# A change to a kernel

A Trainium2 kernel in raw Bass. Each change is traced through the code before it is run; then its result is given, and at the end why.

## The inputs

From the reference program:

~~~python
kernel_name = 'mk_decoder_preln_d1_seqx_r8_c8e0a4'
~~~

The reference program's inputs, by name, type and shape:

~~~text
x: float32 [32, 128, 128]
ctx_768: float32 [32, 128, 96]
L0_attn_Wh: float32 [128, 128]
L0_attn_bh: float32 [128]
L0_attn_Wq: float32 [128, 128]
L0_attn_bq: float32 [128]
L0_attn_Wk: float32 [128, 128]
L0_attn_bk: float32 [128]
L0_attn_Wv: float32 [128, 128]
L0_attn_bv: float32 [128]
L0_attn_beta: float32 [128]
L0_attn_ln_w: float32 [128]
L0_attn_ln_b: float32 [128]
L0_attn_Wo: float32 [128, 128]
L0_attn_bo: float32 [128]
L0_xattn_Wq: float32 [128, 1024]
L0_xattn_Wk: float32 [96, 1024]
L0_xattn_Wv: float32 [96, 1024]
L0_xattn_Wo: float32 [1024, 128]
L0_xattn_bo: float32 [128]
L0_ffn_gate_w: float32 [128, 8]
L0_ffn_sh_gate: float32 [128, 256]
L0_ffn_sh_up: float32 [128, 256]
L0_ffn_sh_down: float32 [256, 128]
L0_ffn_rt_gate: float32 [8, 128, 256]
L0_ffn_rt_up: float32 [8, 128, 256]
L0_ffn_rt_down: float32 [8, 256, 128]
~~~

## The kernel

This version passes the check below. Parts that the changes do not touch are left out, as marked.

~~~python
from contextlib import ExitStack
import concourse.bass as bass
from concourse import mybir
F32 = mybir.dt.float32
F32R = mybir.dt.float32r
BF16 = mybir.dt.bfloat16
I32 = mybir.dt.int32
ALU = mybir.AluOpType
ACT = mybir.ActivationFunctionType
AX = mybir.AxisListType
P = 128
class Ring:
# ... lines 13 to 16 left out
    def add(self, name, engine):
        self.index[name] = len(self.order)
        self.nth.append(self.engine.count(engine) + 1)
        self.order.append(name)
        self.engine.append(engine)
# ... lines 22 to 25 left out
    def freed(self, name):
        k = self.index[name]
        return self.emptied[self.engine[k]], self.nth[k]
# ... lines 29 to 36 left out
def decoder_layer(nc, x, ctx_in, Wh, bh, Wq, bq, Wk, bk, Wv, bv, beta, ln_w, ln_b, Wo, bo,
                  XWq, XWk, XWv, XWo, Xbo, gate_w, sh_gate, sh_up, sh_down, rt_gate, rt_up, rt_down,
                  r_scratch, routed, out):
    B, S, D = x.shape
    DE = ctx_in.shape[2]
    INNER = XWq.shape[1]
    DH = 64
    XH = INNER // DH
    AH = 16
    E, _, I = rt_gate.shape
    GB = 4
    NG = B // GB
    NC = 4
    NK = INNER // P
    EPS = 1e-5
# ... lines 52 to 59 left out
    with ctx:
        def sb(name, shape, dt=F32):
            return ctx.enter_context(nc.sbuf_tensor(name, shape, dt))
        def sem(name):
            return ctx.enter_context(nc.semaphore(name))
# ... lines 65 to 69 left out
        wo = sb("wo", [P, D])
        bq_col = sb("bq_col", [P, 1])
        b_hkv = sb("b_hkv", [P, 3 * D])
        beta_bc = sb("beta_bc", [P, D])
        lnw_bc = sb("lnw_bc", [P, D])
        lnb_bc = sb("lnb_bc", [P, D])
        bo_bc = sb("bo_bc", [P, D])
        xbo_bc = sb("xbo_bc", [P, D])
        xwq_hi = sb("xwq_hi", [P, INNER], F32R)
        xwq_lo = sb("xwq_lo", [P, INNER], F32R)
        xwk_hi = sb("xwk_hi", [DE, INNER], F32R)
        xwk_lo = sb("xwk_lo", [DE, INNER], F32R)
        xwv_hi = sb("xwv_hi", [DE, INNER], F32R)
        xwv_lo = sb("xwv_lo", [DE, INNER], F32R)
        xwo = sb("xwo", [P, NK, D])
        xin = sb("xin", [P, 2, GB, D])
# ... lines 86 to 91 left out
        xn = sb("xn", [P, GB, D])
        xnT = sb("xnT", [P, GB * S])
        qsT = sb("qsT", [P, GB * S])
        hkv = sb("hkv", [P, GB, 3 * D + AH])
        kvm = sb("kvm", [P, GB, KVW])
        rden1 = sb("rden1", [P, GB, AH])
        attn = sb("attn", [P, GB, D])
        hw = sb("hw", [P, GB, D])
# ... lines 100 to 105 stand in the diff
        rstd = sb("rstd", [P, 3, GB])
        qT = sb("qT", [P, 2, NK, 2 * S])
        kT = sb("kT", [P, 2, NK, 2 * S])
# ... lines 109 to 115 left out
        gate = sb("gate", [P, E])
        sh_gu = sb("sh_gu", [P, 2 * I])
        sh_dn = sb("sh_dn", [P, I // P, D])
        before = sb("before", [P, P], BF16)
# ... lines 120 to 123 left out
        st3 = sb("st3", [P, GB, 6])
        mv3 = sb("mv3", [P, 2, GB, 2])
        var3 = sb("var3", [P, GB])
# ... lines 127 to 149 left out
        part = sb("part", [1, E, E])
# ... lines 151 to 159 left out
        rawq = prob[:, 0, 0:INNER]
        rawk = prob[0:DE, 0, INNER:2 * INNER]
        rawv = prob[0:DE, 1, 0:INNER]
# ... lines 163 to 174 left out
        act4T = carve(2, I)
        yo = probT[:, 0, 0:RING * D].rearrange("p (a b) -> p a b", a=RING)
        bank = [ctx.enter_context(nc.psum_tensor(f"bank{i}", [P, 512], F32)) for i in range(8)]
# ... lines 178 to 183 stand in the diff
        wr_in = sem("routed_weights_landed")
        x_in = [sem("x_landed_even"), sem("x_landed_odd")]
        c_in = [sem("ctx_landed_even"), sem("ctx_landed_odd")]
        consts = sem("constants_ready")
# ... lines 188 to 194 stand in the diff
        k_sig = sem("k_sigmoid")
        hi_in = [sem("ctxT_high_part"), sem("x1T_high_part")]
        gate_in = sem("gate_terms")
        x1_in = sem("x1_ready")
        x1b_in = sem("x1_and_bias_ready")
        chain = sem("dve_chain")
        s_ready = sem("scores_ready")
        max_done = sem("row_max_done")
        exp_done = sem("exp_done")
# ... lines 204 to 210 stand in the diff
        oh_in = sem("onehot_ready")
        tanh_in = sem("gate_tanh")
        act_in = sem("ffn_activation")
# ... lines 214 to 231 left out
        at_copied = sem("activation_turned_copied")
        dn_ready = sem("down_ready")
        y_done = sem("y_done")
# ... lines 235 to 261 stand in the diff
                    "turn gated": [(10, "act")], "output": [(11, "dve")], "turn context": [(13, "dve")],
                    "turn x1": [(12, "dve")]}
        F_BANKS = {"turn h": [("h", "act")], "logits": [("l", "dve")],
# ... lines 265 to 273 stand in the diff
            for b in range(NC):
                if live(n):
                    r1.add(("T", n, b), "act")
# ... lines 277 to 283 stand in the diff
                    r1.add(("out", n - 1), "dve")
                if b == 2 and live(n):
                    r1.add(("PV", n, 0), "act")
                for g, step in steps_at(PE_S1, S1_AT, n, b):
                    for u, engine in S1_BANKS[step]:
                        r2.add((g, u), engine)
                for g, step in steps_at(PE_F, F_AT, n, b):
# ... lines 291 to 297 stand in the diff
        @block.sync
        def _(sp):
            def load_x(g):
                sp.dma_start(xin[:, g % 2], x[GB * g:GB * g + GB].rearrange("b s d -> s b d"))\
                    .then_inc(x_in[g % 2], 16)
# ... lines 303 to 322 stand in the diff
            sp.dma_start(sh_dn[:], sh_down.rearrange("(k p) n -> p k n", p=P)).then_inc(wm_in, 16)
            sp.wait_ge(consts, CONSTS)
            sp.dma_start(routed[E * REGION:E * REGION + P, :], blank[:]).then_inc(blank_in, 16)
            for g in range(2, NG):
                sp.wait_ge(x1_in, g - 1)
                load_x(g)
                sp.wait_ge(*r2.made((g - 2, 13)))
                load_ctx(g)
            sp.wait_ge(s_ready, 4 * B)
            gu_v = rt_gu.rearrange("p (e c) -> p e c", e=E)
            sp.dma_start(gu_v[:, :, 0:I], rt_gate.rearrange("e h i -> h e i")).then_inc(wr_in, 16)
            sp.dma_start(gu_v[:, :, I:], rt_up.rearrange("e h i -> h e i")).then_inc(wr_in, 16)
            sp.dma_start(rt_dn.rearrange("p (k n) -> p k n", n=D),
                         rt_down.rearrange("e (k p) n -> p (e k) n", p=P)).then_inc(wr_in, 16)
            sp.wait_ge(table, 1)
            for e in range(E):
                tail = sp.value_load(tail_i[0:1, e:e + 1], min_val=e * REGION, max_val=e * REGION + TOKENS)
                sp.dma_start(routed[bass.ds(tail, P), :], blank[:]).then_inc(blank_in, 16)
            sp.wait_ge(blank_in, 16 * (E + 1))
            sp.wait_ge(routed_in[0], 16 * B // 2)
            sp.wait_ge(routed_in[1], 16 * B // 2)
            sp.wait_ge(table, TABLE_CHAIN)
            for j in range(TILES):
                if j >= RING:
                    sp.wait_ge(out_in[j % RING], 16 * (j // RING))
                first_row = sp.value_load(row_tab[0:1, j:j + 1], min_val=0, max_val=E * REGION)
                sp.dma_start(rec[:, j % RING, :], routed[bass.ds(first_row, P), :]).then_inc(rec_in[j % RING], 16)
        @block.gpsimd
# ... lines 351 to 369 stand in the diff
                    nc.gpsimd.tensor_tensor(hb[:], hkv[:, :, 0:D], spread(lnb_bc[:], 1, GB), ALU.mult)\
                        .then_inc(gate_in, 1)
                if step == "rstd of attention":
                    rstd_of(1, g)
                if step == "rstd of x1":
                    rstd_of(2, g)
                if step == "residual":
# ... lines 377 to 390 stand in the diff
                        pool.wait_ge(routed_in[g % 2], 16 * GB * (g // 2))
                    pool.wait_ge(score_in, g + 1)
                    nc.gpsimd.tensor_tensor(record[:, g % 2, :, 0:D], h3[:], spread(score[:, 1], 2, D), ALU.mult)\
# ... lines 394 to 405 left out
            def norm_probs(m, c):
# ... lines 407 to 409 left out
                nc.gpsimd.tensor_tensor(view, view, spread(rden[:, m % 2, c * NC:(c + 1) * NC], 2, S), ALU.mult)\
                    .then_inc(norm_done, 1)
            nc.gpsimd.memset(neg_half[:], -0.5).then_inc(consts, 1)
            nc.gpsimd.memset(ident[:], 0.0).then_inc(consts, 1)
            pool.wait_ge(consts, 2)
# ... lines 415 to 431 stand in the diff
            pool.wait_ge(consts, CONSTS_S1 + 1)
            nc.gpsimd.affine_select(out=before[:], in_=before[:], compare_op=ALU.is_gt, fill=0.0, base=0,
                                    pattern=[[1, P]], channel_multiplier=-1).then_inc(consts, 1)
            nc.gpsimd.memset(ones16[:], 1.0).then_inc(consts, 1)
            ramp = dict(channel_multiplier=0, allow_small_or_imprecise_dtypes=True)
            nc.gpsimd.iota(expert_m[:], [[0, GB], [1, E]], base=-E, **ramp).then_inc(consts, 1)
            nc.gpsimd.iota(next_row[:], [[REGION, E]], base=0, **ramp).then_inc(consts, 1)
            nc.gpsimd.memset(blank[:, 0:2 * D], 0.0).then_inc(consts, 1)
            nc.gpsimd.iota(blank[:, 2 * D:].bitcast(I32), [[0, 1]], base=TOKENS, channel_multiplier=1)\
                .then_inc(consts, 1)
            s1(0, "rstd of attention")
            nc.gpsimd.iota(region[:], [[REGION, E]], base=0, **ramp).then_inc(consts, 1)
            nc.gpsimd.iota(steps[:], [[0, E], [P, TOKENS // P]], base=0, **ramp).then_inc(consts, 1)
            nc.gpsimd.iota(tile_no[:], [[1, TILES], [0, E]], base=0, **ramp).then_inc(consts, 1)
            nc.gpsimd.iota(tile_off[:], [[P, TILES]], base=0, **ramp).then_inc(consts, 1)
            nc.gpsimd.memset(upto[:], 1.0).then_inc(consts, 1)
# ... lines 448 to 454 stand in the diff
                        norm_probs(n, 2)
                        norm_probs(n, 3)
                    if b == 2 and live(n + 1):
                        norm_probs(n + 1, 0)
                        norm_probs(n + 1, 1)
                    for g, step in steps_at(POOL_S1, S1_AT, n, b):
                        if g > 0 or step not in EARLY:
                            s1(g, step)
                    for g, step in steps_at(POOL_F, F_AT, n, b):
# ... lines 464 to 474 left out
        def _(dve):
            linked = [0]
            def link(ins):
                ins.then_inc(chain, 1)
                linked[0] += 1
                dve.wait_ge(chain, linked[0])
            def stats_of(k, src):
                for b in range(GB):
                    last = nc.vector.bn_stats(stats[:, k, b, :], src[:, b, :])
# ... lines 484 to 490 stand in the diff
            def s1(g, step):
# ... lines 492 to 497 stand in the diff
                        if u == 1 and g > 0:
                            dve.wait_ge(gate_in, g)
                        nc.vector.tensor_tensor(hkv[:, u - 1, 0:3 * D], ps[:, 0:3 * D], b_hkv[:], ALU.add)\
                            .then_inc(r2.emptied["dve"], 1)
                if step == "mask":
                    for u in (6, 7):
                        ps = made(r2, (g, u))
                        for j in range(2):
                            last = nc.vector.tensor_tensor(kvm[:, 2 * (u - 6) + j, :],
                                                           ps[:, j * KVW:(j + 1) * KVW], head_mask[:], ALU.mult)
                        last.then_inc(r2.emptied["dve"], 1)
                if step == "attention":
                    for u in (8, 9):
# ... lines 511 to 513 left out
                        link(nc.vector.reciprocal(rden1[:, b0:b0 + 2, :], v[:, :, D:KVW]))
                        for j in range(2):
                            last = nc.vector.tensor_tensor(
                                attn[:, b0 + j, :].rearrange("p (m h) -> p m h", h=AH),
                                v[:, j, 0:D].rearrange("p (m h) -> p m h", h=AH),
                                spread(rden1[:, b0 + j, :], 1, D // AH), ALU.mult)
                        last.then_inc(r2.emptied["dve"], 1)
                    dve.wait_ge(*r2.freed((g, 9)))
                    stats_of(1, attn)
                if step == "gating, first half":
                    dve.wait_ge(stat_in[1], g + 1)
                    dve.wait_ge(gate_in, g + 1)
                    for b in range(GB):
                        last = nc.vector.scalar_tensor_tensor(out=attn[:, b, :], in0=attn[:, b, :],
                                                              scalar=mv[:, 1, b, 0:1], in1=hw[:, b, :],
                                                              op0=ALU.subtract, op1=ALU.mult)
                    link(last)
                if step == "gating, second half":
                    dve.wait_ge(rstd_in[1], g + 1)
                    for b in range(GB):
                        last = nc.vector.scalar_tensor_tensor(out=attn[:, b, :], in0=attn[:, b, :],
                                                              scalar=rstd[:, 1, b:b + 1], in1=hb[:, b, :],
                                                              op0=ALU.mult, op1=ALU.add)
                    last.then_inc(normed[1], 1)
                if step == "x1":
# ... lines 539 to 544 stand in the diff
                    dve.wait_ge(*r2.freed((g, 11)))
                    nc.vector.scalar_tensor_tensor(out=x1[:], in0=x1[:], scalar=0.0, in1=xin[:, g % 2],
# ... lines 547 to 552 stand in the diff
                    nc.vector.tensor_tensor(ctxT_lo[:, g % 2], ps[0:DE, :], ctxT_hi[:, g % 2].bitcast(F32),
                                            ALU.subtract).then_inc(r2.emptied["dve"], 1)
                if step == "x1^T low":
                    ps = made(r2, (g, 12))
                    dve.wait_ge(hi_in[1], g + 1)
                    nc.vector.tensor_tensor(xn2T_lo[:, g % 2], ps[:], xn2T_hi[:, g % 2].bitcast(F32),
                                            ALU.subtract).then_inc(r2.emptied["dve"], 1)
            def ffn(g, step):
                if step == "normalise":
                    dve.wait_ge(rstd3_in, g + 1)
                    for b in range(GB):
                        last = nc.vector.tensor_scalar(h3[:, b, :], x2[:, g % 2, b, :], mv3[:, g % 2, b, 0:1],
                                                       rstd3[:, b:b + 1], ALU.subtract, ALU.mult)
                    last.then_inc(h3_in, 1)
                if step == "route":
# ... lines 568 to 573 left out
                    dve.wait_ge(*r2.freed((g, "l")))
                    link(nc.vector.tensor_tensor(found[:], found[:], expert_m[:], ALU.mult))
                    link(nc.vector.tensor_reduce(pick[:], found[:], AX.X, ALU.min))
                    nc.vector.tensor_tensor(onehot[:], expert_m[:], spread(pick[:], 2, E), ALU.is_equal)\
                        .then_inc(oh_in, 1)
                if step in ("activate 0", "activate 1"):
# ... lines 580 to 582 left out
                    nc.vector.scalar_tensor_tensor(out=act3[:, k, :], in0=tanh3[:], scalar=1.0, in1=gps[:],
                                                   op0=ALU.add, op1=ALU.mult).then_inc(r2.emptied["dve"], 1)
                    ups = made(r2, (g, f"u{k}"))
                    dve.wait_ge(*r2.freed((g, f"g{k}")))
                    nc.vector.scalar_tensor_tensor(out=act3[:, k, :], in0=act3[:, k, :], scalar=0.5, in1=ups[:],
                                                   op0=ALU.mult, op1=ALU.mult).then_inc(r2.emptied["dve"], 1)
                if step == "rows":
# ... lines 590 to 597 left out
                    link(nc.vector.tensor_tensor(rank[:], rank[:], onehot[:], ALU.mult))
                    link(nc.vector.tensor_reduce(row_f[:], rank[:], AX.X, ALU.add))
# ... lines 600 to 602 left out
                if step == "shared":
# ... lines 604 to 606 left out
                    nc.vector.tensor_tensor(record[:, g % 2, :, D:2 * D], ps[:].rearrange("p (b n) -> p b n", n=D),
                                            x2[:, g % 2], ALU.add).then_inc(r2.emptied["dve"], 1)
                    dve.wait_ge(*r2.freed((g, "d")))
# ... lines 610 to 619 left out
            def empty_qk(part, pair, i):
                ps = made(r1, (part, pair, i))
                dst = qT if part == "q" else kT
                nc.vector.tensor_copy(dst[:, pair % 2, 2 * i:2 * i + 2, :],
                                      ps[:].rearrange("p (k n) -> p k n", k=2)).then_inc(r1.emptied["dve"], 1)
            def empty_v(m, half):
                ps = made(r1, ("v", m, half))
                nc.vector.tensor_copy(V[:, m % 2, half * 512:(half + 1) * 512], ps[:])\
                    .then_inc(r1.emptied["dve"], 1)
            def residual(m):
                g, b = m // GB, m % GB
                ps = made(r1, ("out", m))
                dve.wait_ge(x1b_in, g + 1)
                nc.vector.tensor_tensor(x2[:, g % 2, b, :], ps[:, 0:D], x1b[:, g % 3, b, :], ALU.add)\
# ... lines 634 to 640 stand in the diff
                    ins.then_inc(table, 1)
                    count[0] += 1
                    dve.wait_ge(table, count[0])
                next_link(nc.vector.tensor_tensor(cnt[:], next_row[0:1, :], region[:], ALU.subtract))
                next_link(nc.vector.tensor_tensor(over[:], spread(cnt[:], 2, TOKENS // P), steps[:], ALU.is_gt))
                next_link(nc.vector.tensor_reduce(ntiles[:], over[:], AX.X, ALU.add))
                next_link(nc.vector.tensor_tensor(part[:], spread(ntiles[:], 1, E), upto[:], ALU.mult))
                next_link(nc.vector.tensor_reduce(tiles_to[:], part[:], AX.X, ALU.add))
                next_link(nc.vector.tensor_tensor(passed[:], spread(tiles_to[:], 1, TILES), tile_no[:], ALU.is_le))
                next_link(nc.vector.tensor_reduce(t_expert[:], passed[:], AX.X, ALU.add))
                next_link(nc.vector.tensor_tensor(before_t[:], passed[:], spread(ntiles[:], 1, TILES), ALU.mult))
                next_link(nc.vector.tensor_reduce(t_first[:], before_t[:], AX.X, ALU.add))
                next_link(nc.vector.scalar_tensor_tensor(out=t_row[:], in0=t_first[:], scalar=-float(P),
                                                         in1=tile_off[:], op0=ALU.mult, op1=ALU.add))
                next_link(nc.vector.scalar_tensor_tensor(out=t_row[:], in0=t_expert[:], scalar=float(REGION),
                                                         in1=t_row[:], op0=ALU.mult, op1=ALU.add))
# ... lines 657 to 659 left out
            for n in range(FIRST, LAST + 1):
                for b in range(NC):
# ... lines 662 to 664 left out
                        reciprocal(n + 1, 0)
                    if b % 2 == 0 and live(n + 1):
                        row_max(n + 1, b)
# ... lines 668 to 692 stand in the diff
                        if g == 0 and step == "route":
                            dve.wait_ge(consts, CONSTS)
                        ffn(g, step)
                        if g == NG - 1 and step == "rows":
                            dve.wait_ge(*r2.freed((g, "k")))
                            nc.vector.tensor_copy(tail_i[:], next_row[0:1, :]).then_inc(table, 1)
                            tile_table()
            def activate(j):
# ... lines 701 to 704 left out
                nc.vector.scalar_tensor_tensor(out=act4[:, j % 2], in0=tanh4[:, j % 2], scalar=1.0, in1=ps[:, 0:I],
                                               op0=ALU.add, op1=ALU.mult).then_inc(act_half, 1)
                dve.wait_ge(act_half, j + 1)
                nc.vector.scalar_tensor_tensor(out=act4[:, j % 2], in0=act4[:, j % 2], scalar=0.5,
                                               in1=ps[:, I:2 * I], op0=ALU.mult, op1=ALU.mult)\
                    .then_inc(act_done, 1)
            def finish(j):
# ... lines 712 to 714 left out
                nc.vector.tensor_tensor(yo[:, j % RING, :], bank[6 + j % 2][:, 0:D], rec[:, j % RING, D:2 * D],
                                        ALU.add).then_inc(y_done, 1)
# ... lines 717 to 722 left out
        def _(act):
# ... lines 724 to 726 left out
            def s1(g, step):
                if step == "copy x^T":
                    nc.scalar.copy(xnT[:], made(r2, (g, 0))[:]).then_inc(r2.emptied["act"], 1)
                if step == "sigmoids":
                    ps = made(r2, (g, 5))
                    if g == 0:
                        act.wait_ge(w_in, 16 * 5)
                    nc.scalar.activation(qsT[:], ps[:], ACT.Sigmoid, bias=bq_col[:]).then_inc(r2.emptied["act"], 1)
                    act.wait_ge(*r2.freed((g, 4)))
                    nc.scalar.activation(hkv[:, :, D:2 * D], hkv[:, :, D:2 * D], ACT.Sigmoid).then_inc(k_sig, 1)
                if step == "copy gated^T":
                    nc.scalar.copy(gT[:], made(r2, (g, 10))[:]).then_inc(r2.emptied["act"], 1)
                if step == "context high":
                    nc.scalar.copy(ctxT_hi[:, g % 2], made(r2, (g, 13))[0:DE, :]).then_inc(hi_in[0], 1)
                if step == "x1^T high":
                    nc.scalar.copy(xn2T_hi[:, g % 2], made(r2, (g, 12))[:]).then_inc(hi_in[1], 1)
            def ffn(g, step):
                if step == "copy h^T":
                    nc.scalar.copy(h3T[:], made(r2, (g, "h"))[:]).then_inc(r2.emptied["act"], 1)
# ... lines 746 to 760 left out
            def empty_T(m, c):
                nc.scalar.copy(probT[:, m % 2, c * 512:(c + 1) * 512], made(r1, ("T", m, c))[:])\
                    .then_inc(r1.emptied["act"], 1)
            def empty_PV(m, j):
                nc.scalar.copy(oT[:, m % 2, j * 512:(j + 1) * 512], made(r1, ("PV", m, j))[:])\
                    .then_inc(r1.emptied["act"], 1)
            def empty_qk(part, pair, i):
                ps = made(r1, (part, pair, i))
                dst = qT if part == "q" else kT
                nc.scalar.copy(dst[:, pair % 2, 2 * i:2 * i + 2, :],
                               ps[:].rearrange("p (k n) -> p k n", k=2)).then_inc(r1.emptied["act"], 1)
            bc = lambda v: v.partition_broadcast(P)
            act.dma_start(b_hkv[:, 0:D], bc(bh)).then_inc(wb_in, 16)
# ... lines 774 to 806 stand in the diff
                if j < TILES:
                    act.wait_ge(ft_ready, j + 1)
                    nc.scalar.copy(recT[:, j % 2], bank[j % 2][:, 0:P]).then_inc(ft_copied, 1)
# ... lines 810 to 815 left out
                if 0 <= j - 2 < TILES:
# ... lines 817 to 819 left out
                    nc.scalar.copy(act4T[:, j % 2], bank[4 + j % 2][:, 0:I]).then_inc(at_copied, 1)
        @block.tensor
        def _(pe):
            def claim(ring, name):
                tenant = ring.tenant(name)
                if tenant is not None:
                    pe.wait_ge(*ring.freed(tenant))
                return ring.bank(name)
            def turned(g, u, src, wide=D):
                ps = claim(r2, (g, u))
                for b in range(GB):
                    last = pe.transpose(ps[0:wide, b * S:(b + 1) * S], src[:, b, 0:wide], ident[:])
                last.then_inc(r2.ready, 1)
            def s1(g, step):
                if step == "turn x":
                    pe.wait_ge(normed[0], g + 1)
                    turned(g, 0, xn)
                if step in ("project first pair", "project second pair"):
                    pe.wait_ge(*r2.freed((g, 0)))
                    for u in ((1, 2) if step == "project first pair" else (3, 4)):
# ... lines 840 to 844 left out
                if step == "k^T v":
# ... lines 846 to 853 left out
                if step == "q k^T v":
                    for u in (8, 9):
                        ps = claim(r2, (g, u))
                        pe.wait_ge(*r2.freed((g, u - 2)))
# ... lines 858 to 862 left out
                if step == "turn gated":
                    pe.wait_ge(normed[1], g + 1)
                    turned(g, 10, attn)
                if step == "output":
# ... lines 867 to 873 stand in the diff
                    last.then_inc(r2.ready, 1)
                if step == "turn context":
                    pe.wait_ge(c_in[g % 2], 16 * (g // 2 + 1))
# ... lines 877 to 883 stand in the diff
                    turned(g, "h", h3)
                if step == "logits":
                    ps = claim(r2, (g, "l"))
                    pe.wait_ge(*r2.freed((g, "h")))
                    if g == 0:
                        pe.wait_ge(wm_in, 16 * 4)
                    for b in range(GB):
                        last = pe.matmul(ps[:, b * E:(b + 1) * E], h3T[:, b * S:(b + 1) * S], gate[:],
                                         start=True, stop=True)
                    last.then_inc(r2.ready, 1)
                if step in ("gate and up 0", "gate and up 1"):
# ... lines 895 to 911 left out
                if step == "down":
                    ps = claim(r2, (g, "d"))
                    pe.wait_ge(*r2.freed((g, "u1")))
                    for b in range(GB):
                        for k in range(I // P):
                            last = pe.matmul(ps[:, b * D:(b + 1) * D], act3[:, k, b * S:(b + 1) * S], sh_dn[:, k, :],
                                             start=(k == 0), stop=(k == I // P - 1))
                    last.then_inc(r2.ready, 1)
# ... lines 920 to 927 stand in the diff
                    for half in range(2):
                        rows = slice(DH * half, DH * half + DH)
                        last = pe.matmul(bank[half][:, i * S:(i + 1) * S], qT[rows, pair % 2, 4 * j + i, cols],
                                         kT[rows, pair % 2, 4 * j + i, cols], start=True, stop=True)
                        if i == 3:
                            last.then_inc(s_ready, 1)
            def turn_probs(m, c):
                ps = claim(r1, ("T", m, c))
# ... lines 936 to 939 left out
                last.then_inc(r1.ready, 1)
            def prob_v(m, j):
                ps = claim(r1, ("PV", m, j))
                pe.wait_ge(*r1.freed(("v", m, j)))
                pe.wait_ge(*r1.freed(("T", m, 2 * j + 1)))
# ... lines 945 to 948 left out
                                         V[:, m % 2, h * DH:(h + 1) * DH], probT[:, m % 2, p * S:(p + 1) * S],
                                         start=True, stop=True)
                last.then_inc(r1.ready, 1)
# ... lines 952 to 957 stand in the diff
                last.then_inc(r1.ready, 1)
            def product3(ps, w_hi_, w_lo_, t_hi, t_lo):
# ... lines 960 to 962 left out
            def make_qk(part, pair, i):
                ps = claim(r1, (part, pair, i))
                g = pair // 2
                cols = slice((pair % 2) * 2 * S, (pair % 2) * 2 * S + 2 * S)
# ... lines 967 to 973 stand in the diff
                    if part == "q":
                        last = product3(dst, xwq_hi[:, w], xwq_lo[:, w], xn2T_hi[:, g % 2, cols],
                                        xn2T_lo[:, g % 2, cols])
                    else:
                        last = product3(dst, xwk_hi[:, w], xwk_lo[:, w], ctxT_hi[:, g % 2, cols],
                                        ctxT_lo[:, g % 2, cols])
                last.then_inc(r1.ready, 1)
            def make_v(m, half):
                ps = claim(r1, ("v", m, half))
                g, b = m // GB, m % GB
                keys, cols = slice(b * S, (b + 1) * S), slice(half * 512, (half + 1) * 512)
                if m == 0:
                    pe.wait_ge(w_lo, 3)
                product3(ps[:], ctxT_hi[:, g % 2, keys], ctxT_lo[:, g % 2, keys], xwv_hi[:, cols], xwv_lo[:, cols])\
                    .then_inc(r1.ready, 1)
            pe.wait_ge(consts, CONSTS_FIRST)
            for n in range(FIRST, LAST + 1):
                for b in range(NC):
# ... lines 992 to 997 left out
                    if qk_of(n, b):
                        make_qk(*qk_of(n, b))
# ... lines 1000 to 1005 left out
                    for g, step in steps_at(PE_S1, S1_AT, n, b):
                        if g == 0 and step == "project first pair":
# ... lines 1008 to 1013 left out
            pe.wait_ge(*r2.freed((NG - 1, "d")))
# ... lines 1015 to 1069 left out
~~~

## The check

Each version is built for the chip and then run in the instruction-level simulator with its race detector on. The run must end, and the outputs must be finite and agree with the reference within bounds. A version can fail by a data race, a semaphore race, a deadlock, NaN or inf, wrong values, a read of memory that it has not written, or a refusal by the build. The simulator fills memory that was never written with NaN and refuses most reads of bytes that still belong to an earlier tile.

## Change 1, to the kernel above

~~~diff
--- before.py
+++ after.py
@@ -100,6 +100,7 @@
         hb = sb("hb", [P, GB, D])
         gT = sb("gT", [P, GB * S])
         x1 = sb("x1", [P, GB, D])
+        x1n = sb("x1n", [P, GB, D])
         stats = sb("stats", [P, 3, GB, 6])
         mv = sb("mv", [P, 3, GB, 2])
         var_eps = sb("var_eps", [P, 3, GB])
@@ -178,6 +179,7 @@
         w_in = sem("s1_weights_landed")
         wx_in = [sem("cross_q_weights_landed"), sem("cross_k_weights_landed"), sem("cross_v_weights_landed")]
         wo_in = sem("output_weights_landed")
+        xwo_in = sem("cross_output_weights_landed")
         wb_in = sem("bias_rows_landed")
         wl_in = sem("norm_and_output_rows_landed")
         wm_in = sem("ffn_weights_landed")
@@ -188,7 +190,6 @@
         w_hi = sem("cross_weights_high_part")
         w_lo = sem("cross_weights_low_part")
         stat_in = [sem("stats_of_x"), sem("stats_of_attention"), sem("stats_of_x1")]
-        eps_in = [sem("var_of_x"), sem("var_of_attention"), sem("var_of_x1")]
         rstd_in = [sem("rstd_of_x"), sem("rstd_of_attention"), sem("rstd_of_x1")]
         centred = [sem("x_centred"), sem("x1_centred")]
         normed = [sem("x_normalised"), sem("attention_gated"), sem("x1_normalised")]
@@ -204,7 +205,6 @@
         rec_done = sem("reciprocal_done")
         norm_done = sem("probabilities_normalised")
         x2_in = sem("x2_statistics")
-        eps3 = sem("ffn_var")
         rstd3_in = sem("ffn_rstd")
         h3_in = sem("ffn_normalised")
         top_in = sem("top_logit")
@@ -235,27 +235,29 @@
         r1 = Ring(bank[2:6], sem("r1_made"), {"act": sem("r1_emptied_act"), "dve": sem("r1_emptied_dve")})
         r2 = Ring(bank[6:8], sem("r2_made"), {"act": sem("r2_emptied_act"), "dve": sem("r2_emptied_dve")})
         FIRST, LAST = -7, B + GB
-        S1_AT = [-7, -5] + [GB * g - 7 for g in range(2, NG)]
+        S1_AT = [FIRST] + [GB * g - 6 for g in range(1, NG)]
         F_AT = [GB * g + GB for g in range(NG)]
         PE_S1 = {(0, 2): "turn x", (0, 3): "project first pair", (1, 0): "project second pair",
                  (1, 1): "project q", (1, 2): "k^T v", (1, 3): "q k^T v", (2, 2): "turn gated",
-                 (2, 3): "output", (3, 0): "turn context", (3, 2): "turn x1"}
+                 (2, 0): "turn context", (2, 3): "output", (3, 2): "turn x1"}
         ACT_S1 = {(0, 2): "copy x^T", (1, 1): "sigmoids", (2, 2): "copy gated^T",
-                  (3, 0): "context high", (3, 2): "x1^T high"}
+                  (2, 0): "context high", (3, 2): "x1^T high"}
         DVE_S1 = {(0, 0): "stats of x", (0, 3): "first pair", (1, 0): "second pair", (1, 2): "mask",
                   (1, 3): "attention", (2, 0): "gating, first half", (2, 1): "gating, second half",
-                  (2, 3): "x1", (3, 0): "context low", (3, 2): "x1^T low"}
+                  (2, 2): "context low", (2, 3): "x1", (3, 2): "x1^T low"}
         POOL_S1 = {(0, 0): "rstd of x", (0, 1): "normalise x", (1, 1): "gate terms",
-                   (1, 3): "rstd of attention", (2, 3): "rstd of x1", (3, 0): "residual",
-                   (3, 1): "normalise x1"}
+                   (1, 3): "rstd of attention", (2, 3): "rstd of x1", (3, 0): "normalise x1",
+                   (3, 1): "residual"}
         PE_F = {(1, 0): "turn h", (1, 1): "logits", (1, 2): "gate and up 0", (1, 3): "rank",
                 (3, 0): "gate and up 1", (4, 1): "down"}
         ACT_F = {(1, 0): "copy h^T", (1, 1): "score", (1, 2): "tanh 0", (3, 0): "tanh 1"}
         DVE_F = {(0, 3): "normalise", (1, 1): "route", (1, 2): "activate 0", (1, 3): "rows",
                  (3, 0): "activate 1", (4, 1): "shared"}
         POOL_F = {(0, 2): "rstd", (2, 0): "record", (4, 2): "scatter"}
+        MOVED = {(1, "stats of x"): (-4, 3), (1, "rstd of x"): (-4, 2), (1, "normalise x"): (-4, 3)}
         def steps_at(table_, starts, n, b):
-            return [(g, table_[n - a, b]) for g, a in enumerate(starts) if (n - a, b) in table_]
+            return [(g, step) for g, a in enumerate(starts) for at, step in table_.items()
+                    if MOVED.get((g, step), (a + at[0], at[1])) == (n, b)]
         S1_BANKS = {"turn x": [(0, "act")], "project first pair": [(1, "dve"), (2, "dve")],
                     "project second pair": [(3, "dve"), (4, "dve")], "project q": [(5, "act")],
                     "k^T v": [(6, "dve"), (7, "dve")], "q k^T v": [(8, "dve"), (9, "dve")],
@@ -265,9 +267,13 @@
                    "gate and up 0": [("g0", "dve"), ("u0", "dve")], "rank": [("k", "dve")],
                    "gate and up 1": [("g1", "dve"), ("u1", "dve")], "down": [("d", "dve")]}
         def qk_of(n, i):
-            part = "q" if n % 2 else "k"
+            if n == -4:
+                return "k", 0, i
+            part = "k" if n % 2 else "q"
             pair = (n + 3) // 2 if n % 2 else (n + 2) // 2
-            return (part, pair, i) if 0 <= pair < B // 2 else None
+            return (part, pair, i) if (part == "k") <= pair < B // 2 else None
+        def qk_engine(n, i):
+            return "act" if i % 2 or n == -4 else "dve"
         def live(m):
             return 0 <= m < B
         for n in range(FIRST, LAST + 1):
@@ -277,7 +283,7 @@
                 if b % 2 and live(n + 1):
                     r1.add(("v", n + 1, b // 2), "dve")
                 if qk_of(n, b):
-                    r1.add(qk_of(n, b), "act" if b % 2 else "dve")
+                    r1.add(qk_of(n, b), qk_engine(n, b))
                 if b == 0 and live(n - 1):
                     r1.add(("PV", n - 1, 1), "act")
                 if b == 1 and live(n - 1):
@@ -291,7 +297,8 @@
                     for u, engine in F_BANKS[step]:
                         r2.add((g, u), engine)
         CONSTS_FIRST = 3
-        CONSTS_S1 = CONSTS_FIRST + 2 + D // AH + 1
+        CONSTS_BIAS = CONSTS_FIRST + 3
+        CONSTS_S1 = CONSTS_BIAS + D // AH
         CONSTS = CONSTS_S1 + 13
         TABLE_CHAIN = 14
         block = ctx.enter_context(nc.Block())
@@ -303,20 +310,25 @@
             def load_ctx(g):
                 sp.dma_start(ctx_nat[:, g % 2], ctx_in[GB * g:GB * g + GB].rearrange("b s d -> s b d"))\
                     .then_inc(c_in[g % 2], 16)
+            bc = lambda v: v.partition_broadcast(P)
             load_x(0)
             sp.dma_start(wkvh[:, 0:D], Wh).then_inc(w_in, 16)
             sp.dma_start(wkvh[:, D:2 * D], Wk).then_inc(w_in, 16)
             sp.dma_start(wkvh[:, 2 * D:], Wv).then_inc(w_in, 16)
             sp.dma_start(wq[:], Wq).then_inc(w_in, 16)
             sp.dma_start(bq_col[:], bq.rearrange("(p o) -> p o", o=1)).then_inc(w_in, 16)
+            sp.dma_start(rawk, XWk).then_inc(wx_in[0], 16)
+            sp.dma_start(lnw_bc[:], bc(ln_w)).then_inc(wl_in, 16)
+            sp.dma_start(lnb_bc[:], bc(ln_b)).then_inc(wl_in, 16)
+            sp.dma_start(wo[:], Wo).then_inc(wo_in, 16)
+            sp.dma_start(rawq, XWq).then_inc(wx_in[1], 16)
+            load_ctx(0)
+            sp.dma_start(bo_bc[:], bc(bo)).then_inc(wl_in, 16)
+            sp.dma_start(xbo_bc[:], bc(Xbo)).then_inc(wl_in, 16)
+            sp.dma_start(rawv, XWv).then_inc(wx_in[2], 16)
             load_x(1)
-            sp.dma_start(wo[:], Wo).then_inc(wo_in, 16)
-            load_ctx(0)
-            sp.dma_start(rawq, XWq).then_inc(wx_in[0], 16)
-            sp.dma_start(rawk, XWk).then_inc(wx_in[1], 16)
-            sp.dma_start(rawv, XWv).then_inc(wx_in[2], 16)
             load_ctx(1)
-            sp.dma_start(xwo[:], XWo.rearrange("(j p) n -> p j n", p=P)).then_inc(wo_in, 16)
+            sp.dma_start(xwo[:], XWo.rearrange("(j p) n -> p j n", p=P)).then_inc(xwo_in, 16)
             sp.dma_start(gate[:], gate_w).then_inc(wm_in, 16)
             sp.dma_start(sh_gu[:, 0:I], sh_gate).then_inc(wm_in, 16)
             sp.dma_start(sh_gu[:, I:], sh_up).then_inc(wm_in, 16)
@@ -351,19 +363,19 @@
         def _(pool):
             def rstd_of(k, g):
                 pool.wait_ge(stat_in[k], g + 1)
-                nc.gpsimd.tensor_scalar(var_eps[:, k], mv[:, k, :, 1], EPS, None, ALU.add).then_inc(eps_in[k], 1)
-                pool.wait_ge(eps_in[k], g + 1)
                 nc.gpsimd.tensor_tensor(rstd[:, k], var_eps[:, k], neg_half[:], ALU.pow).then_inc(rstd_in[k], 1)
             def normalise(dst, src, k, c, g):
                 pool.wait_ge(rstd_in[k], g + 1)
                 nc.gpsimd.tensor_tensor(dst, src, spread(mv[:, k, :, 0], 2, D), ALU.subtract).then_inc(centred[c], 1)
-                pool.wait_ge(centred[c], g + 1)
+                pool.wait_ge(centred[c], g)
                 nc.gpsimd.tensor_tensor(dst, dst, spread(rstd[:, k], 2, D), ALU.mult).then_inc(normed[k], 1)
             def s1(g, step):
                 if step == "rstd of x":
                     rstd_of(0, g)
-                if step == "normalise x":
+                if step == "normalise x" and g > 0:
                     normalise(xn[:], xin[:, g % 2], 0, 0, g)
+                if step == "normalise x1" and g > 0:
+                    normalise(x1n[:], x1[:], 2, 1, g)
                 if step == "gate terms":
                     pool.wait_ge(*r2.freed((g, 4)))
                     nc.gpsimd.tensor_tensor(hw[:], hkv[:, :, 0:D], spread(lnw_bc[:], 1, GB), ALU.mult)
@@ -377,14 +389,9 @@
                     pool.wait_ge(x1_in, g + 1)
                     nc.gpsimd.tensor_tensor(x1b[:, g % 3], x1[:], spread(xbo_bc[:], 1, GB), ALU.add)\
                         .then_inc(x1b_in, 1)
-                if step == "normalise x1":
-                    pool.wait_ge(x1b_in, g + 1)
-                    normalise(x1[:], x1[:], 2, 1, g)
             def ffn(g, step):
                 if step == "rstd":
-                    pool.wait_ge(x2_in, GB * (g + 1))
-                    nc.gpsimd.tensor_scalar(var3[:], mv3[:, g % 2, :, 1], EPS, None, ALU.add).then_inc(eps3, 1)
-                    pool.wait_ge(eps3, g + 1)
+                    pool.wait_ge(x2_in, g + 1)
                     nc.gpsimd.tensor_tensor(rstd3[:], var3[:], neg_half[:], ALU.pow).then_inc(rstd3_in, 1)
                 if step == "record":
                     if g >= 2:
@@ -415,17 +422,16 @@
             nc.gpsimd.affine_select(out=ident[:], in_=ident[:], compare_op=ALU.not_equal, fill=1.0, base=0,
                                     pattern=[[-1, P]], channel_multiplier=1).then_inc(consts, 1)
             s1(0, "rstd of x")
-            s1(0, "normalise x")
             nc.gpsimd.memset(hkv[:, :, 3 * D:], 1.0).then_inc(consts, 1)
             nc.gpsimd.memset(head_mask[:], 0.0).then_inc(consts, 1)
+            pool.wait_ge(wb_in, 16 * 4)
+            nc.gpsimd.tensor_tensor(b_hkv[:, 0:D], b_hkv[:, 0:D], beta_bc[:], ALU.add).then_inc(consts, 1)
             hm = head_mask[:].rearrange("p (m h) -> p m h", h=AH)
             for d in range(D // AH):
-                pool.wait_ge(consts, CONSTS_FIRST + 2 + d)
+                pool.wait_ge(consts, CONSTS_BIAS - 1 if d == 0 else CONSTS_BIAS + d)
                 nc.gpsimd.affine_select(out=hm, in_=hm, compare_op=ALU.not_equal, fill=1.0, base=-AH * d,
                                         pattern=[[0, KVW // AH], [-1, AH]], channel_multiplier=1)\
                     .then_inc(consts, 1)
-            pool.wait_ge(wb_in, 16 * 4)
-            nc.gpsimd.tensor_tensor(b_hkv[:, 0:D], b_hkv[:, 0:D], beta_bc[:], ALU.add).then_inc(consts, 1)
             pool.wait_ge(wl_in, 16 * 4)
             s1(0, "gate terms")
             nc.gpsimd.memset(before[:], 1.0).then_inc(consts, 1)
@@ -448,7 +454,7 @@
             pool.wait_ge(consts, CONSTS - 1)
             nc.gpsimd.affine_select(out=upto[:], in_=upto[:], compare_op=ALU.is_ge, fill=0.0, base=0,
                                     pattern=[[1, E], [-1, E]], channel_multiplier=0).then_inc(consts, 1)
-            EARLY = ("rstd of x", "normalise x", "gate terms", "rstd of attention")
+            EARLY = ("rstd of x", "gate terms", "rstd of attention")
             for n in range(FIRST, LAST + 1):
                 for b in range(NC):
                     if b == 0 and live(n):
@@ -484,7 +490,14 @@
                 link(last)
                 for b in range(GB):
                     last = nc.vector.bn_aggr(mv[:, k, b, :], stats[:, k, b, :])
-                last.then_inc(stat_in[k], 1)
+                link(last)
+                nc.vector.tensor_scalar(var_eps[:, k], mv[:, k, :, 1], EPS, None, ALU.add).then_inc(stat_in[k], 1)
+            def normalise_first(dst, src, k):
+                dve.wait_ge(rstd_in[k], 1)
+                for b in range(GB):
+                    last = nc.vector.tensor_scalar(dst[:, b, :], src[:, b, :], mv[:, k, b, 0:1], rstd[:, k, b:b + 1],
+                                                   ALU.subtract, ALU.mult)
+                last.then_inc(normed[k], 1)
             def made(ring, name):
                 dve.wait_ge(*ring.made(name))
                 return ring.bank(name)
@@ -492,6 +505,9 @@
                 if step == "stats of x":
                     dve.wait_ge(x_in[g % 2], 16 * (g // 2 + 1))
                     stats_of(0, xin[:, g % 2])
+                    if g == 0:
+                        dve.wait_ge(consts, CONSTS_FIRST)
+                        normalise_first(xn, xin[:, 0], 0)
                 if step in ("first pair", "second pair"):
                     for u in ((1, 2) if step == "first pair" else (3, 4)):
                         ps = made(r2, (g, u))
@@ -539,6 +555,8 @@
                     ps = made(r2, (g, 11))
                     if g == 0:
                         dve.wait_ge(wl_in, 16 * 4)
+                    else:
+                        dve.wait_ge(x1b_in, g)
                     t = ps[:].rearrange("p (b n) -> p b n", n=D)
                     nc.vector.tensor_tensor(x1[:], t, spread(bo_bc[:], 1, GB), ALU.add)\
                         .then_inc(r2.emptied["dve"], 1)
@@ -547,6 +565,8 @@
                                                    op0=ALU.max, op1=ALU.add).then_inc(x1_in, 1)
                     dve.wait_ge(x1_in, g + 1)
                     stats_of(2, x1)
+                    if g == 0:
+                        normalise_first(x1n, x1, 2)
                 if step == "context low":
                     ps = made(r2, (g, 13))
                     dve.wait_ge(hi_in[0], g + 1)
@@ -634,7 +654,9 @@
                     .then_inc(r1.emptied["dve"], 1)
                 dve.wait_ge(*r1.freed(("out", m)))
                 link(nc.vector.bn_stats(st3[:, b, :], x2[:, g % 2, b, :]))
-                nc.vector.bn_aggr(mv3[:, g % 2, b, :], st3[:, b, :]).then_inc(x2_in, 1)
+                link(nc.vector.bn_aggr(mv3[:, g % 2, b, :], st3[:, b, :]))
+                if b == GB - 1:
+                    nc.vector.tensor_scalar(var3[:], mv3[:, g % 2, :, 1], EPS, None, ALU.add).then_inc(x2_in, 1)
             def tile_table():
                 count = [1]
                 def next_link(ins):
@@ -668,25 +690,27 @@
                         row_max(n + 1, b + 1)
                     if b % 2 and live(n + 1):
                         empty_v(n + 1, b // 2)
-                    if b % 2 == 0 and qk_of(n, b):
+                    if qk_of(n, b) and qk_engine(n, b) == "dve":
                         empty_qk(*qk_of(n, b))
                     if b == 1 and live(n - 1):
                         residual(n - 1)
-                    if n == FIRST + 1 and b == 0:
+                    if (n, b) == (FIRST + 1, 1):
                         dve.wait_ge(w_hi, 1)
+                        nc.vector.tensor_tensor(xwk_lo[:], rawk, xwk_hi[:].bitcast(F32), ALU.subtract)\
+                            .then_inc(w_lo, 1)
+                    if (n, b) == (FIRST + 2, 2):
+                        dve.wait_ge(w_hi, 2)
                         nc.vector.scalar_tensor_tensor(out=xwq_lo[:], in0=rawq, scalar=DH ** -0.5,
                                                        in1=xwq_hi[:].bitcast(F32), op0=ALU.mult,
                                                        op1=ALU.subtract).then_inc(w_lo, 1)
-                    if n == FIRST + 2 and b == 0:
-                        dve.wait_ge(w_hi, 2)
-                        nc.vector.tensor_tensor(xwk_lo[:], rawk, xwk_hi[:].bitcast(F32), ALU.subtract)\
-                            .then_inc(w_lo, 1)
-                    if n == FIRST + 3 and b == 0:
+                    if (n, b) == (FIRST + 3, 1):
                         dve.wait_ge(w_hi, 3)
                         nc.vector.tensor_tensor(xwv_lo[:], rawv, xwv_hi[:].bitcast(F32), ALU.subtract)\
                             .then_inc(w_lo, 1)
                     for g, step in steps_at(DVE_S1, S1_AT, n, b):
                         if g == 0 and step == "first pair":
+                            dve.wait_ge(consts, CONSTS_BIAS)
+                        if g == 0 and step == "mask":
                             dve.wait_ge(consts, CONSTS_S1)
                         s1(g, step)
                     for g, step in steps_at(DVE_F, F_AT, n, b):
@@ -774,33 +798,29 @@
             act.dma_start(b_hkv[:, D:2 * D], bc(bk)).then_inc(wb_in, 16)
             act.dma_start(b_hkv[:, 2 * D:], bc(bv)).then_inc(wb_in, 16)
             act.dma_start(beta_bc[:], bc(beta)).then_inc(wb_in, 16)
-            act.dma_start(lnw_bc[:], bc(ln_w)).then_inc(wl_in, 16)
-            act.dma_start(lnb_bc[:], bc(ln_b)).then_inc(wl_in, 16)
-            act.dma_start(bo_bc[:], bc(bo)).then_inc(wl_in, 16)
-            act.dma_start(xbo_bc[:], bc(Xbo)).then_inc(wl_in, 16)
             for n in range(FIRST, LAST + 1):
                 for b in range(NC):
                     if live(n):
                         empty_T(n, b)
                     if live(n + 1):
                         exp_chunk(n + 1, b)
-                    if b % 2 and qk_of(n, b):
+                    if qk_of(n, b) and qk_engine(n, b) == "act":
                         empty_qk(*qk_of(n, b))
                     if b == 0 and live(n - 1):
                         empty_PV(n - 1, 1)
                     if b == 2 and live(n):
                         empty_PV(n, 0)
-                    if n == FIRST + 1 and b == 0:
+                    for g, step in steps_at(ACT_S1, S1_AT, n, b):
+                        s1(g, step)
+                    if (n, b) == (FIRST, 3):
                         act.wait_ge(wx_in[0], 16)
+                        nc.scalar.copy(xwk_hi[:], rawk).then_inc(w_hi, 1)
+                    if (n, b) == (FIRST + 1, 2):
+                        act.wait_ge(wx_in[1], 16)
                         nc.scalar.mul(xwq_hi[:], rawq, DH ** -0.5).then_inc(w_hi, 1)
-                    if n == FIRST + 2 and b == 0:
-                        act.wait_ge(wx_in[1], 16)
-                        nc.scalar.copy(xwk_hi[:], rawk).then_inc(w_hi, 1)
-                    if n == FIRST + 3 and b == 0:
+                    if (n, b) == (FIRST + 2, 3):
                         act.wait_ge(wx_in[2], 16)
                         nc.scalar.copy(xwv_hi[:], rawv).then_inc(w_hi, 1)
-                    for g, step in steps_at(ACT_S1, S1_AT, n, b):
-                        s1(g, step)
                     for g, step in steps_at(ACT_F, F_AT, n, b):
                         ffn(g, step)
             for j in range(TILES + 2):
@@ -867,7 +887,7 @@
                     ps = claim(r2, (g, 11))
                     pe.wait_ge(*r2.freed((g, 10)))
                     if g == 0:
-                        pe.wait_ge(wo_in, 16 * 2)
+                        pe.wait_ge(wo_in, 16)
                     for b in range(GB):
                         last = pe.matmul(ps[:, b * D:(b + 1) * D], gT[:, b * S:(b + 1) * S], wo[:],
                                          start=True, stop=True)
@@ -877,7 +897,7 @@
                     turned(g, 13, ctx_nat[:, g % 2], DE)
                 if step == "turn x1":
                     pe.wait_ge(normed[2], g + 1)
-                    turned(g, 12, x1)
+                    turned(g, 12, x1n)
             def ffn(g, step):
                 if step == "turn h":
                     pe.wait_ge(h3_in, g + 1)
@@ -920,8 +940,10 @@
             def scores(m, j):
                 pair, cols = m // 2, slice((m % 2) * S, (m % 2) * S + S)
                 if j == 0 and m % 2 == 0:
-                    pe.wait_ge(*r1.freed(("k", pair, 2)))
-                    pe.wait_ge(*r1.freed(("k", pair, 3)))
+                    pe.wait_ge(*r1.freed(("q", pair, 2)))
+                    pe.wait_ge(*r1.freed(("q", pair, 3)))
+                    if m == 0:
+                        pe.wait_ge(*r1.freed(("k", pair, 3)))
                 if 2 * m + j > 0:
                     pe.wait_ge(exp_done, NC * m + 2 * j)
                 for i in range(4):
@@ -952,6 +974,8 @@
             def out_product(m):
                 ps = claim(r1, ("out", m))
                 pe.wait_ge(*r1.freed(("PV", m, 1)))
+                if m == 0:
+                    pe.wait_ge(xwo_in, 16)
                 for k in range(NK):
                     last = pe.matmul(ps[:, 0:D], oT[:, m % 2, k * S:(k + 1) * S], xwo[:, k, :],
                                      start=(k == 0), stop=(k == NK - 1))
@@ -967,7 +991,7 @@
                 if i == 0:
                     pe.wait_ge(*r2.freed((g, 12 if part == "q" else 13)))
                     if pair == 0:
-                        pe.wait_ge(w_lo, 1 if part == "q" else 2)
+                        pe.wait_ge(w_lo, 1 if part == "k" else 2)
                 for c in range(2):
                     w = slice((2 * i + c) * P, (2 * i + c + 1) * P)
                     dst = ps[:, c * 2 * S:(c + 1) * 2 * S]
~~~

### Trace

1. The diff in order.
 - New `x1n` buffer, 2 KiB per partition. `xwo_in` is added; `eps_in` and `eps3` go.
 - `S1_AT` becomes -7, -2, 2, 6, ...; "turn context" and its copies move to (2,0)/(2,0)/(2,2). Pool's x1 steps swap. `MOVED` covers three g=1 steps.
 - `qk_of` swaps parity and puts k pair 0 at n=-4, emptied by ACT.
 - `CONSTS_BIAS` = 6.
 - SP loads are reordered and norm rows move to SP. `wx_in[0]` is now k, `[1]` q.
 - Epsilon adds move from Pool to DVE. For g=0, DVE does both normalisations. The centred wait is `g`. `x2_in` counts groups.
 - x1 waits on `x1b_in`. The high/low weight splits are reordered.
 - PE waits change for `wo_in`, `xwo_in`, scores and `w_lo`.

2. Epsilon on DVE. `link(last)` after `bn_aggr` makes DVE wait before `tensor_scalar(var_eps...)` reads `mv`. The Trainium skill says DVE's drain does not make a same-engine read-after-write safe, so this link is needed, and it is there. `stat_in[k]` rises once per group and Pool waits g+1.
 Can DVE overwrite `var_eps[:, k]` while Pool's pow reads it? k=0, g=1: DVE already waited `rstd_in[0]` ≥ 1 in `normalise_first`. k=0 later: "first pair" needs PE's turn, which needs `normed[0]`. k=1: "gating, second half" waits `rstd_in[1]`. k=2: `x1b_in` ≥ g comes from Pool's residual of g-1, queued after that rstd and normalise. Closed.

3. Centred count. `normalise` runs only for g>0, so the g=1 subtract brings `centred` to 1, and the wait asks for 1. At g=5 both are 5. The mult cannot read an unfinished subtract.

4. First normalisation. DVE waits `rstd_in[0]` ≥ 1 and `consts` ≥ 3. Pool reaches 3 without DVE, then runs rstd after `stat_in[0]`. There is no cycle. At g=0 of x1, DVE waits `rstd_in[2]` from Pool at (-5,3); Pool's earlier waits are for DVE work up to the attention statistics at (-6,3), its own constants and loads. In the loop, "normalise x" and "normalise x1" for g=0 are guarded off, so `normed` rises once per group.

5. Constants. 3, hkv ones 4, mask zero 5, bias 6, then eight selects to 14. Select 0 waits 5, select 1 waits 7, select 7 waits 13: each asks for its predecessor. The d=0 wait of 5 has a sixth increment already queued, the bias add. Could that add stand in for the memset? Each Q7 core takes its instructions in order, and an instruction completes only when all eight cores are done. The fifth increment is therefore the memset. DVE "first pair" waits 6, covering `b_hkv`; "mask" waits 14. PE's read of the ones column comes after DVE's first pairs, which waited 6 ≥ 4. `CONSTS_S1` stays 14.

6. `x1` and `x1n` reuse. At group g DVE writes `x1` after `x1b_in` ≥ g. Pool's subtract of g-1 was itself waited on through `centred`, and the residual's read is the increment awaited. For g=0 the other reader is DVE itself, and its later `link` waits, before x1 of g=1, cover that read. `x1n` at g+1: Pool waits `rstd_in[2]`, itself behind `stat_in[2]`, which DVE raises after "x1^T low" of g saw bank 12 made. PE had finished reading by then. `xn` for g=1 is likewise behind DVE's "first pair" of g=0.

7. `MOVED`. Pool at (-4,2) takes rstd of x(1), while DVE produces its statistics at (-4,3). Does DVE need Pool in between? DVE at (-4,1) needs `w_hi` 3; at (-4,2) it needs bank 12, from `normed[2]`, raised by DVE at (-5,3). Nothing comes from later Pool work. No deadlock.

8. r2 order for g=0 on PE: 0; 1,2; 3,4; 5; 6,7; 8,9; 13; 10; 11; 12. DVE empties 1,2,3,4,6,7,8,9,13,11,12 and ACT 0,5,10, both matching the ring. Claim of 11 needs 13 freed at DVE (-5,2), before "x1".
 Later groups collide with F. At n≡3, b=0, PE makes 3,4 then g1,u1; DVE does second pair then "activate 1". At n≡1, b=2, 12 comes before g0,u0 on every engine printed, S1 before F. PE's claims wait only on emptyings that sit earlier in the consumers' order. Closed.

9. q/k timing. n=-4: k pair 0. n=-3 gives k with pair 0, and `(part == "k") <= pair` rejects it. n=-2: q0. n=-1: k1. n=0: q1. In general k p is at 2p-3, q p at 2p-2, scores(2p) at 2p-1. The slot `pair % 2` was last read by scores(2p-3) at n=2p-4, issued earlier on PE, whose matmuls complete in order.
 Scores wait q2 (DVE) and q3 (ACT). Every k emptying precedes those in each engine's count, so k is covered, including pair 0 on ACT alone. The ring add, `empty_qk` on DVE and on ACT all use `qk_engine`.

10. Group supply. Context of g is turned at 4g-4 and k pair 2g starts at 4g-3; x1 is turned at 4g-3 and q pair 2g starts at 4g-2. Group 0: context at -5, k at -4; x1 at (-4,2), q at -2. `ctxT` slot reuse at 4g+4 follows v of m=4g+3 at 4g+2. `make_qk` also waits `freed` of 12 or 13.

11. Weights. ACT splits k (-7,3), q (-6,2), v (-5,3), on `wx_in[0]`, `[1]`, `[2]`, and SP loads rawk, rawq, rawv under those same indices. DVE writes lows at (-6,1), (-5,2), (-4,1) with `w_hi` 1, 2, 3. PE asks `w_lo` 1 for k, 2 for q, 3 for v. The raw areas lie in `prob`: `rawk` and `rawq` are first overwritten by exp for m=0, which is behind scores and so behind the q low part; `rawv` is first overwritten by exp for m=1, and v's low part precedes any V. `wl_in` is awaited at its full 64 everywhere printed. `wo_in` now has one DMA and waits 16; `xwo` has its own 16 before out_product(0).

12. FFN variance. `x2_in` rises once when b=3, after the fourth linked `bn_aggr`; Pool waits g+1. Could `var3` be rewritten under Pool's pow? DVE "normalise" of g waits `rstd3_in` ≥ g+1 at 4g+4, before the next residual group ends at 4g+8. `mv3` keeps two slots. Closed.

13. xin reuse. `load_x(g)` waits `x1_in` ≥ g-1, so x1 of g-2 has read the slot, and the statistics and normalisation are before it. `load_ctx(g)` waits bank 13 of g-2. New DVE operands are fp32 SBUF with [P,1] scalars of one dtype, legal for the engine.

14. Weighing. No fault was found. The PE loop's order around make_qk is partly left out, but the diff leaves it unaltered and the q/k change mainly swaps parity. The riskiest new access is DVE's write of `x1` while Pool may still read it for `x1n` and `x1b`; `dve.wait_ge(x1b_in, g)` closes it. The forecast is a clean run.

Verdict before the run: it passes the check (chance of passing: 86 in 100).

### Result

The version deadlocked.

~~~text
DeadlockException: Deadlock detected!
simulate(): machine quiescent with 31 timeline(s) still parked — deadlock:
  core 0 I-1011: parked on SemWait { wait: SyncWait { sync_type: semaphore, id: 138, ant_name: Some("reciprocal_done"), wait_mode: sem_ge_imm, wait_value: Some(19), wait_reg: None }, receive_overhead_ns: 35 }
  core 0 I-2246: parked on SemWait { wait: SyncWait { sync_type: semaphore, id: 188, ant_name: Some("r2_emptied_dve"), wait_mode: sem_ge_imm, wait_value: Some(49), wait_reg: None }, receive_overhead_ns: 11 }
  core 0 I-4286: parked on SemWait { wait: SyncWait { sync_type: semaphore, id: 136, ant_name: Some("row_max_done"), wait_mode: sem_ge_imm, wait_value: Some(39), wait_reg: None }, receive_overhead_ns: 8 }
[cut]
~~~

## Trying a fix

The change makes bank 13 at (2, 0) but puts "context low", which empties it, at (2, 2) on DVE. Ring `r2` counts 11 DVE emptyings per S1 group; adding F's interleaved ones, (3, 13) at n=8, b=0 is number 48 and (0, "d") at n=8, b=1 is 49. DVE runs "shared" of group 0 at (8, 1), raising only 48, then waits for `r2.freed((0, "d"))`, 49, which needs its own later "context low". The printed `r2_emptied_dve` wait for 49 fits this, or PE's claim of bank 11. Waits for `row_max_done` 39 and `reciprocal_done` 19 likely belong to m=9 at n=8, starved by DVE; the list is cut. Step 8 missed n≡0, b=1. "context low" must precede "shared". Slot (2, 1) does, since S1 precedes F, but its dictionary key is taken: swap with "gating, second half".

~~~diff
--- before.py
+++ after.py
@@ -244,6 +244,6 @@
                   (2, 0): "context high", (3, 2): "x1^T high"}
         DVE_S1 = {(0, 0): "stats of x", (0, 3): "first pair", (1, 0): "second pair", (1, 2): "mask",
-                  (1, 3): "attention", (2, 0): "gating, first half", (2, 1): "gating, second half",
-                  (2, 2): "context low", (2, 3): "x1", (3, 2): "x1^T low"}
+                  (1, 3): "attention", (2, 0): "gating, first half", (2, 1): "context low",
+                  (2, 2): "gating, second half", (2, 3): "x1", (3, 2): "x1^T low"}
         POOL_S1 = {(0, 0): "rstd of x", (0, 1): "normalise x", (1, 1): "gate terms",
                    (1, 3): "rstd of attention", (2, 3): "rstd of x1", (3, 0): "normalise x1",
~~~

DVE now empties 13 as 48 and "d" as 49, in ring order, for every group. No count or buffer changes. "turn gated" on PE now waits for `normed[1]` from DVE's same slot; that step needs only Pool's earlier rstd, so a cycle would need DVE's earlier (2, 2) work to depend on PE work after "turn gated", which is unlikely. The left-out PE loop and a fault hidden past n=8 are the remaining risks. Chance of passing: 88 in 100.

The patched version passed the check.

The run confirms that "context low" at `(2, 1)` ends the deadlock and that "gating, second half" is sound at `(2, 2)`; nothing was run on a chip. The patch cures the fault: DVE empties in ring order. It gives up one beat between the gating and "turn gated", now both at `(2, 2)`. Moving "down" and "shared" to `(4, 2)` would also put 13 first, untested. That the waits for `row_max_done` 39 and `reciprocal_done` 19 belong to m=9 remains a likely reading, since the list is cut and part of the lines that raise and await them is left out.

## Why change 1 failed

The rule comes from the code: `Ring.add` numbers each engine's emptyings in PE's order, and `freed` returns that number, so the count names a bank only if the engine empties in ring order. Before the change "turn context" and "context low" shared slot (3, 0), one beat ahead of "down" and "shared", which kept that order. DVE's queue is in order and its wait needs an increment from its own later step, so a chip would hang too (not run).

The trace in hindsight. Step 8 went wrong. It tested n≡3, b=0 and n≡1, b=2, then closed with "PE's claims wait only on emptyings that sit earlier in the consumers' order". The class n≡0 was never tried, although the changed line `(2, 2): "context low"` put a DVE consumer two beats after its PE producer at `(2, 0)`, with "down" and "shared" at `(4, 1)` between them. The group 0 order it did list has no F steps, so it could not show the clash. Adding `GB * g - 6 + 2` and `GB * g + GB + 4` gives n≡0 for both. The step also looked only at PE's claims and not at DVE's own wait after "shared", which is printed.

To carry over. When a schedule table moves a step in a ring whose semaphore counts follow producer order, list for each consumer engine every emptying between the producer's beat and the consumer's beat, over all residues of the overlapping pipelines, and include the engine's waits on its own emptyings.
